# A change to a kernel

A Trainium2 kernel in Tile. Each change is traced through the code before it is run; then its result is given, and at the end why.

## The inputs

From the reference program:

~~~python
kernel_name = 'mk_macaron_d2_jaxref_r8_3ea459'
~~~

The reference program's inputs, by name, type and shape:

~~~text
L0_attn_hidden_states: float32 [4, 512, 256]
L0_attn_Wq: float32 [256, 256]
L0_attn_Wk: float32 [256, 256]
L0_attn_Wv: float32 [256, 256]
L0_attn_Wo: float32 [256, 256]
L0_ffn_wq_gate: int32 [704, 256]
L0_ffn_s_gate: float32 [704]
L0_ffn_wq_up: int32 [704, 256]
L0_ffn_s_up: float32 [704]
L0_ffn_wq_down: int32 [256, 704]
L0_ffn_s_down: float32 [256]
L1_attn_Wq: float32 [256, 256]
L1_attn_Wkv: float32 [256, 128]
L1_attn_Wo: float32 [256, 256]
L1_attn_bo: float32 [256]
L1_ffn_w1: float32 [704, 256]
L1_ffn_w2: float32 [704, 256]
L1_ffn_w3: float32 [256, 704]
~~~

## The kernel

This version passes the check below.

~~~python
from contextlib import ExitStack
import numpy as np
import concourse.bass as bass
import concourse.tile as tile
from concourse import mybir
from concourse.masks import make_identity
from concourse._compat import with_exitstack
F32 = mybir.dt.float32
FR = mybir.dt.float32r
BF = mybir.dt.bfloat16
I32 = mybir.dt.int32
AF = mybir.ActivationFunctionType
ALU = mybir.AluOpType
AX = mybir.AxisListType
PSUM = bass.MemoryType.PSUM
NB = 4
T = 512
NC = 4
D = 256
HID = 704
NMT = 11
EPS_LN = 1e-5
EPS_Q = 1e-8
PLAN = {
    "lnw": 0.048, "dw": 0.02, "va": -3.2452, "w1": (3.5346, 5.1402, 5.179, 5.8036), "la": 9.696, "lo": 16.587,
    "F000": (-4.7797, -3.9955, 0.5991, 0.6131), "F010": (-2.4824, -1.3829, 0.446, 0.02),
    "F020": (-1.3638, -1.0988, 0.2537, 0.02), "F030": (0.0651, 4.5821, 0.553, 0.052),
    "F001": (5.7086, 7.3629, 0.5108, 0.546), "F100": (8.4238, 9.8336, 0.177, -0.008),
    "F011": (10.2798, 11.4356, 0.4612, -0.091), "F110": (12.5985, 13.3474, 0.4119, 0),
    "F021": (13.7131, 15.2214, 0.181, 0.6814), "F120": (16.1663, 17.4558, 0.1237, 0.057),
    "F031": (17.7281, 19.4342, 0.1794, 0.3572), "F130": (20.6779, 21.4536, 0.097, 0.191),
    "F101": (22.2195, 24.7748, 0.25, 0.0563), "F111": (25.133, 28.5272, 0.2253, 0.8704),
    "F121": (30.2389, 31.997, 0.3174, 0.35), "F131": (32.8792, 33.14, 0.45, -0.035),
    "q": (-5.5246, -4.6753, -4.4543, -3.8, -3.9803, -3.4013),
    "q0": (-2.587, -2.298, -2.236, -1.8988, -1.881, -2.3788),
    "q1": (-0.8449, -0.4249, -0.5049, 0.0611, -0.5218, 0.7637), "fill0": -1.2442, "fill": 0.044,
    "p1": (0.0032, 1.0032), "p10": (-1.1381, -0.5831), "p11": (-0.4778, -0.4629), "p2": (-0.017, 0.963),
    "post": (4.1284, 4.1912), "f2": 0.0459,
}
NEG = -1e30
AFTER = mybir.DependencyInfo(mybir.DependencyClass.Sync, mybir.DependencyReason.DATA)
FLOOR = -3e38
NMM, NSC, NOV = 3, 4, 1
NP, NTMP, NRT, NH, NH5 = 6, 4, 4, 5, 1
VS = 17
@with_exitstack
def macaron(ctx, tc, x, gu0, wd0, s0, sd0, wa0, wq1, wkv1, wo1, bo1, gu1, wd1,
            cs, krow, qrow, out):
    nc = tc.nc
    V, S, G, PE, SY = nc.vector, nc.scalar, nc.gpsimd, nc.tensor, nc.sync
    con = ctx.enter_context(tc.tile_pool(name="con", bufs=1))
    wrk = ctx.enter_context(tc.tile_pool(name="wrk", bufs=2))
    drp = ctx.enter_context(tc.tile_pool(name="drp", bufs=2, space=bass.MemoryType.DRAM))
    pmm = ctx.enter_context(tc.tile_pool(name="pmm", bufs=NMM, space=PSUM))
    psc = ctx.enter_context(tc.tile_pool(name="psc", bufs=NSC, space=PSUM))
    pov = ctx.enter_context(tc.tile_pool(name="pov", bufs=NOV, space=PSUM))
    X = [con.tile([128, NC, D], F32, name=f"X{b}") for b in range(NB)]
    def load_x(b):
        for c2 in range(2) if b == 0 else ():
            SY.dma_start(X[b][:, 2 * c2:2 * c2 + 2], x[b, 256 * c2:256 * c2 + 256].rearrange("(c p) d -> p c d", p=128))
        if b:
            SY.dma_start(X[b], x[b].rearrange("(c p) d -> p c d", p=128))
    load_x(0)
    wtile = con.tile([128, T], BF, name="wtile")
    V.memset(wtile, 0.0)
    warm = con.tile([128, 1], F32, name="warm")
    G.memset(warm, 0.0)
    S.activation(warm, warm, AF.Silu)
    ident = con.tile([128, 128], F32, name="ident")
    make_identity(nc, ident)
    identb = con.tile([128, 128], BF, name="identb")
    V.tensor_copy(identb, ident)
    mask = con.tile([128, T], BF, name="mask")
    G.memset(mask, 0.0)
    G.affine_select(mask[:, T - 128:T], mask[:, T - 128:T], pattern=[[-1, 128]], compare_op=ALU.is_ge,
                    fill=NEG, base=0, channel_multiplier=1)
    maskT = con.tile([128, 128], BF, name="maskT")
    G.memset(maskT, 0.0)
    G.affine_select(maskT, maskT, pattern=[[1, 128]], compare_op=ALU.is_ge, fill=NEG,
                    base=0, channel_multiplier=-1)
    pw = con.tile([128, NC], F32, name="pw")
    G.memset(pw, -0.5)
    pw_ = pov.tile([128, T], F32, tag="o", name="pwarm")
    for i in range(16):
        PE.matmul(pw_, wtile[:, 0:128], wtile, start=True, stop=True)
    GU = [con.tile([128, 2, 2, HID], FR, name=f"GU{i}") for i in range(2)]
    WD = [con.tile([128, 6, D], FR, name=f"WD{i}") for i in range(2)]
    s0t = con.tile([128, 12], F32, name="s0t")
    sgh = con.tile([128, 6], F32, name="sgh")
    sgu = con.tile([128, 6], F32, name="sgu")
    su2 = con.tile([128, 6], F32, name="su2")
    sdt = con.tile([128, D], F32, name="sdt")
    H2 = HID // 2
    def shift(i, dst, w):
        if i:
            S.activation(dst, w, AF.Copy, bias=-128.0)
        else:
            V.tensor_scalar(dst, w, -128.0, None, ALU.add)
    def load_ffn0():
        for h in range(2):
            for k in range(2):
                for i in range(2):
                    w = wrk.tile([128, T], I32, tag=("hh", "hl")[i], name=f"gus{k}{i}{h}", bufs=NH)[:, 0:H2]
                    (SY if i else S).dma_start(w, gu0[:, k, i, h * H2:h * H2 + H2])
                    shift(i, GU[0][:, k, i, h * H2:h * H2 + H2], w)
        SY.dma_start(s0t, s0)
        SY.dma_start(sdt, sd0.rearrange("(o d) -> o d", o=1).to_broadcast([128, D]))
        V.tensor_scalar(sgh, s0t[:, 0:6], 0.5, None, ALU.mult)
        V.tensor_scalar(su2, s0t[:, 6:12], 2.0, None, ALU.mult)
        V.tensor_tensor(sgu, s0t[:, 0:6], s0t[:, 6:12], ALU.mult)
        G.tensor_scalar(sdt, sdt, 0.25, None, ALU.mult)
        for k in range(3):
            w = wrk.tile([128, 2, D], I32, tag="P", name=f"wds{k}", bufs=NP)
            SY.dma_start(w, wd0[:, 2 * k:2 * k + 2])
            shift(0, WD[0][:, 2 * k:2 * k + 2], w)
    ab = con.tile([128, 12], F32, name="absum")
    sm = con.tile([128, 4], F32, name="abs3")
    thr = con.tile([128, 6], F32, name="thr")
    def ffn1_pieces():
        for i in range(2):
            for k in range(2):
                for h in range(2):
                    yield i, gu1[:, k, i, h * H2:h * H2 + H2], GU[1][:, k, i, h * H2:h * H2 + H2]
        for j in range(3):
            yield 2, wd1[:, 2 * j:2 * j + 2], WD[1][:, 2 * j:2 * j + 2]
    def piece(src, nm):
        n = int(np.prod(src.shape[1:]))
        w = wrk.tile([128, T], F32, tag="tmp", name=nm, bufs=NTMP)[:, 0:n]
        if len(src.shape) == 3:
            w = w.rearrange("p (k d) -> p k d", d=D)
        SY.dma_start(w, src)
        return w
    def load_ffn1():
        def sums(n, i, src):
            def f():
                if n == 0:
                    G.memset(ab, 0.0)
                w = piece(src, f"ws{n}")
                for k, v in enumerate([w] if n < 10 else [w[:, 0], w[0:64, 1]]):
                    S.activation(v, v, AF.Abs, accum_out=ab[0:v.shape[0], n + k:n + k + 1])
            return f
        def level():
            V.tensor_reduce(sm[:, 0:2], ab[:, 0:8].rearrange("p (i n) -> p i n", i=2), AX.X, ALU.add)
            V.tensor_reduce(sm[:, 2:3], ab[:, 8:12], AX.X, ALU.add)
            pg = pmm.tile([128, 512], F32, tag="mm", name="pgam")
            ones = wrk.tile([128, T], F32, tag="tmp", name="ones", bufs=NTMP)[:, 0:128]
            G.memset(ones, 1.0)
            PE.matmul(pg[:, 0:3], ones, sm[:, 0:3], start=True, stop=True)
            V.tensor_scalar(thr[:, 0:3], pg[:, 0:3], 1.0 / (HID * D), EPS_Q, ALU.mult, ALU.add)
            V.tensor_scalar(thr[:, 3:6], thr[:, 0:3], -0.5, None, ALU.mult)
            V.tensor_scalar(thr[:, 0:3], thr[:, 0:3], 0.5, None, ALU.mult)
        def quant(n, i, src, dst):
            def f():
                w = piece(src, f"wq{n}")
                G.tensor_scalar(dst, w, thr[:, 3 + i:4 + i], None, ALU.is_lt)
                V.scalar_tensor_tensor(dst, w, thr[:, i:i + 1], dst.bitcast(F32), ALU.is_gt, ALU.subtract)
            return f
        ps = list(ffn1_pieces())
        return ([sums(n, i, s) for n, (i, s, d) in enumerate(ps)] + [level] +
                [quant(n, i, s, d) for n, (i, s, d) in enumerate(ps)])
    def split(dst, src):
        S.copy(dst[0], src)
        G.tensor_tensor(dst[1], src, dst[0].bitcast(F32), ALU.subtract)
    cst = con.tile([128, 2, T], F32, name="cst")
    bot = con.tile([128, D], F32, name="bot")
    WA = {}
    ws0 = []
    def fetch_attn0(hs):
        if 0 in hs:
            SY.dma_start(cst, cs)
        for h in hs:
            w = wrk.tile([128, 2, D], F32, tag="P", name=f"wa0s{h}", bufs=NP)
            SY.dma_start(w, wa0[:, h])
            ws0.append(w)
    def load_attn0():
        WA[0] = []
        for h in range(4):
            if h == 3:
                fetch_attn0((3,))
            w = ws0[h]
            d = con.tile([128, 2, 2, D], FR, tag=f"wa{h}", name=f"wa0{h}", bufs=1)
            split([d[:, i] for i in range(2)], w)
            WA[0].append(d)
    def load_attn1(hs):
        if not WA.get(1):
            WA[1] = [None] * 4
            SY.dma_start(bot, bo1.rearrange("(o d) -> o d", o=1).to_broadcast([128, D]))
        for h in hs:
            src, n = ((wq1, D), (wkv1, 128), None, (wo1, D))[h]
            w = piece(src, f"w1s{h}") if n == D else wrk.tile([128, T], F32, tag="tmp", name=f"w1s{h}", bufs=NTMP)
            if n != D:
                w = w[:, 0:2 * n].rearrange("p (k d) -> p k d", d=n)
                SY.dma_start(w, src)
            d = con.tile([128, 2, 2, n], FR, tag=f"wa{h}", name=f"wa1{h}", bufs=1)
            split([d[:, i] for i in range(2)], w)
            WA[1][h] = d
    Qs = [con.tile([128, 4, T], BF, name=f"Qs{i}") for i in range(4)]
    Ks = [con.tile([128, 4, T], BF, name=f"Ks{i}") for i in range(4)]
    VA = [con.tile([128, NC, 16 * VS + 16], F32, name=f"VA{i}") for i in range(2)]
    def va_pads():
        for v in VA:
            G.memset(v, 0.0)
            G.memset(v[:, :, 0:16 * VS].rearrange("p c (h e) -> p c h e", e=VS)[:, :, :, 16:17], 1.0)
    def layernorm(b, tag, xt, nb, first=False, halves=False):
        o = {}
        xn = [None] * NC
        def stats(c0, n):
            mv = wrk.tile([128, NC, 2], F32, tag="mv", name=f"mv{tag}{c0}")[:, 0:n]
            rs = o["rs"] = wrk.tile([128, NC], F32, tag="rs", name=f"rs{tag}{c0}")[:, 0:n]
            for i in range(n):
                bs = wrk.tile([128, 6], F32, tag="bs", name=f"bs{tag}{c0 + i}", bufs=4)
                V.bn_stats(bs, X[b][:, c0 + i])
                V.bn_aggr(mv[:, i], bs)
            V.tensor_scalar(rs, mv[:, :, 1], EPS_LN, None, ALU.add)
            mr = o["mr"] = wrk.tile([128, NC], F32, tag="mr", name=f"mr{tag}{c0}")[:, 0:n]
            if not first:
                V.tensor_scalar(mr, mv[:, :, 0], -1.0, None, ALU.mult)
            G.tensor_tensor(rs, rs, pw[:, 0:n], ALU.pow)
            if not first:
                G.tensor_tensor(mr, mr, rs, ALU.mult)
            o["mv"] = mv
        def half(c2):
            def f():
                cs2 = range(2 * c2, 2 * c2 + 2)
                if c2 == 0:
                    o["h"] = wrk.tile([128, 2, T], FR, tag=xt + "h", name=f"xh{tag}", bufs=nb)
                    o["l"] = wrk.tile([128, 2, T], FR, tag=xt + "l", name=f"xl{tag}", bufs=nb)
                if first or halves:
                    stats(2 * c2, 2)
                elif c2 == 0:
                    stats(0, NC)
                mv, rs, mr = o["mv"], o["rs"], o["mr"]
                for c in cs2:
                    i = c % 2 if first or halves else c
                    xn[c] = wrk.tile([128, D], F32, tag="xn", name=f"xn{tag}{c}", bufs=4)
                    if first:
                        V.tensor_scalar(xn[c], X[b][:, c], mv[:, i, 0:1], rs[:, i:i + 1], ALU.subtract, ALU.mult)
                    else:
                        S.activation(xn[c], X[b][:, c], AF.Identity, bias=mr[:, i:i + 1], scale=rs[:, i:i + 1])
                p = pmm.tile([128, 2, D], F32, tag="mm", name=f"lt{tag}{c2}")
                for k in range(2):
                    for c in cs2:
                        PE.transpose(p[:, k, c % 2 * 128:c % 2 * 128 + 128], xn[c][:, k * 128:(k + 1) * 128], ident)
                xh = o["h"][:, :, 256 * c2:256 * c2 + 256]
                S.copy(xh, p)
                V.tensor_tensor(o["l"][:, :, 256 * c2:256 * c2 + 256], p, xh.bitcast(F32), ALU.subtract)
            return f
        return [half(0), half(1)], o
    def ffn(L, b, tag, last=False, big=False, first=False):
        th, xo = layernorm(b, tag, "xf", 1, first)
        ho = {}
        def mtile(m):
            if big:
                p = psc.tile([128, T], F32, tag="s", name=f"p{tag}_{m}")
            else:
                p = pmm.tile([128, T], F32, tag="mm", name=f"p{tag}_{m}")
            n = 0
            for xx in (xo["h"], xo["l"]):
                for k in range(2):
                    w = GU[L][:, k].rearrange("p i h -> p (i h)")
                    PE.matmul(p, w[:, m:m + 128], xx[:, k], start=n == 0, stop=n == 3)
                    n += 1
            return p
        def act(i):
            def f():
                if i < 5:
                    hh = ho["h", i] = wrk.tile([128, T], FR, tag="hh", name=f"hh{tag}{i}", bufs=NH)
                    hl = ho["l", i] = wrk.tile([128, T], FR, tag="hl", name=f"hl{tag}{i}", bufs=NH)
                else:
                    h5 = ho["h", 5] = wrk.tile([128, T], FR, tag="h5", name=f"h5{tag}", bufs=NH5)
                if i < 5:
                    pg = mtile(128 * i)
                    pu = mtile(768 + 128 * i)
                    r = 128
                    g, u = pg, pu
                else:
                    p = mtile(640)
                    r = 64
                    g, u = p[0:64], p[64:128]
                t = wrk.tile([128, T], F32, tag="tmp", name=f"t{tag}_{i}", bufs=NTMP)[0:r]
                h = wrk.tile([128, T], F32, tag="tmp", name=f"h{tag}_{i}", bufs=NTMP)[0:r]
                if L == 0 and big:
                    S.activation(t, g, AF.Silu, scale=s0t[0:r, i:i + 1])
                    V.scalar_tensor_tensor(h, t, su2[0:r, i:i + 1], u, ALU.mult, ALU.mult)
                elif L == 0:
                    S.activation(t, g, AF.Tanh, scale=sgh[0:r, i:i + 1])
                    V.scalar_tensor_tensor(t, t, 1.0, g, ALU.add, ALU.mult)
                    if i < 5:
                        S.activation(h, u, AF.Copy, scale=sgu[:, i:i + 1])
                        G.tensor_tensor(h, t, h, ALU.mult)
                    else:
                        V.scalar_tensor_tensor(h, t, sgu[0:r, i:i + 1], u, ALU.mult, ALU.mult)
                else:
                    S.activation(t, g, AF.Tanh, scale=0.5)
                    V.scalar_tensor_tensor(h, t, 1.0, u, ALU.add, ALU.mult)
                if i < 5:
                    S.copy(hh, h)
                    (V if big and i % 2 or (first or last and big) and i > 2 else G).tensor_tensor(hl, h, hh.bitcast(F32), ALU.subtract)
                else:
                    S.copy(h5[0:64], h)
                    V.tensor_tensor(h5[64:128], h, h5[0:64].bitcast(F32), ALU.subtract)
            return f
        def down(c2):
            def f():
                p = pmm.tile([128, 2, D], F32, tag="mm", name=f"d{tag}_{c2}")
                for cc in range(2):
                    c = 2 * c2 + cc
                    ts = slice(c * 128, (c + 1) * 128)
                    lst = [("h", 5)] + [("h", i) for i in range(5)] + [("l", i) for i in range(5)]
                    for n, (l, i) in enumerate(lst):
                        PE.matmul(p[:, cc], ho[l, i][:, ts], WD[L][:, i], start=n == 0, stop=n == 10)
                xv = X[b][:, 2 * c2:2 * c2 + 2]
                if L == 0:
                    t = wrk.tile([128, 2, D], F32, tag="tmp", name=f"dt{tag}_{c2}", bufs=NTMP)
                    V.tensor_tensor(t, p, sdt.unsqueeze(1).to_broadcast([128, 2, D]), ALU.mult)
                    (V if first else G).tensor_tensor(xv, xv, t, ALU.add)
                else:
                    V.scalar_tensor_tensor(xv, p, 0.25, xv, ALU.mult, ALU.add)
                if last:
                    SY.dma_start(out[b, 256 * c2:256 * c2 + 256].rearrange("(c p) d -> p c d", p=128), xv)
            return f
        return th, [act(i) for i in ((0, 1, 2, 5, 3, 4) if first else (5, 0, 1, 2, 3, 4))], [down(0), down(1)]
    def attn(L, b, tag):
        quick = L == 0 and b == 0
        th, xo = layernorm(b, tag, "xa", 1, halves=quick)
        va = VA[b % 2]
        mr = 96 if L == 0 else 105
        def W(j):
            return [WA[L][j][:, i] for i in range(2)]
        def proj(j, m0, M, nm):
            w = W(j)
            p = pmm.tile([128, T], F32, tag="mm", name=nm)
            n = 0
            for i, xx in ((0, xo["h"]), (1, xo["h"]), (0, xo["l"])):
                for k in range(2):
                    PE.matmul(p[0:M], w[i][:, k, m0:m0 + M], xx[:, k], start=n == 0, stop=n == 5)
                    n += 1
            return p[0:M]
        def tmp(nm):
            return wrk.tile([128, T], F32, tag="rt", name=nm + tag, bufs=NRT)
        def parts(src, dr, nm, own=False, up=False, fast=False):
            M = src.shape[0]
            h, m, l = (2, 1, 0) if up else (0, 1, 2)
            pt = wrk.tile([128, 3, T], BF, tag="tb", name=nm + tag, bufs=2)[128 - M:128]
            r = src if own else tmp(nm + "r")[0:M]
            S.copy(pt[:, h], src)
            V.tensor_tensor(r, src, pt[:, h], ALU.subtract)
            S.copy(pt[:, m], r)
            (V if fast else G).tensor_tensor(pt[:, l], r, pt[:, m], ALU.subtract)
            SY.dma_start(dr.rearrange("i d h t -> (d h) i t"), pt)
        def fill(dst, dr, h0, which):
            ds = dr.rearrange("i d h t -> d i h t")[:, :, h0:h0 + 4]
            for r, q, k in ((0, 0, (1, 3)), (32, (1, 3), 2), (64, (0, 2), (0, 2))):
                i = q if which == "q" else k
                src = ds[:, i[0]:i[1]] if isinstance(i, tuple) else ds[:, i:i + 1].to_broadcast([16, 2, 4, T])
                SY.dma_start(dst[r:r + 32], src)
        def dram(nh, nm):
            return drp.tile([3, 16, nh, T], BF, tag=f"dr{nm}{nh}", name=f"dr{nm}{tag}")
        drs = {}
        def fills(g):
            def f():
                if b == 0:
                    kconst(g)
                fill(Qs[g], drs["q"], 4 * g, "q")
                if L == 0:
                    fill(Ks[g], drs["k"], 4 * g, "k")
                elif g == 0:
                    fill(Ks[b % 2], drs["k"], 0, "k")
            return f
        def rope(j, which):
            def f():
                pa = proj(j, 0, 128, f"pa{which}{tag}")
                pb = proj(j, 128, 128, f"pb{which}{tag}")
                t1, t2, t3, t4 = [tmp(f"r{which}{i}") for i in range(4)]
                cos, sin = cst[:, 0], cst[:, 1]
                V.tensor_tensor(t1, pa, cos, ALU.mult)
                V.tensor_tensor(t4, pa, sin, ALU.mult)
                V.tensor_tensor(t2, pb, sin, ALU.mult)
                V.tensor_tensor(t3, pb, cos, ALU.mult)
                G.tensor_tensor(t1, t1, t2, ALU.subtract)
                (V if quick else G).tensor_tensor(t3, t3, t4, ALU.add)
                dr = dram(16, which)
                parts(t1, dr[:, 0:8], f"ra{which}", True, which == "k")
                parts(t3, dr[:, 8:16], f"rc{which}", True, which == "k", quick)
                drs[which] = dr
            return f
        def q1():
            dr = dram(16, "q")
            for j in range(2):
                parts(proj(0, j * 128, 128, f"pq{j}{tag}"), dr[:, 8 * j:8 * j + 8], f"q{j}")
            drs["q"] = dr
        def k1():
            dr = dram(4, "k")
            kv = tmp("kv")
            S.copy(kv, proj(1, 0, 128, f"pk{tag}"))
            parts(kv[64:128], dr, "k", True, True)
            drs["k"] = dr
            p = pmm.tile([128, NC, 64], F32, tag="mm", name=f"pv{tag}")
            for c in range(NC):
                PE.transpose(p[:, c], kv[0:64, c * 128:(c + 1) * 128], ident[0:64, 0:64])
            dv = va[:, :, 0:4 * VS].rearrange("p c (h e) -> p c h e", e=VS)
            S.copy(dv[:, :, :, 0:16], p.rearrange("p c (h e) -> p c h e", e=16))
        def kconst(i):
            if L == 0:
                SY.dma_start(Ks[i][96:98], krow[6:8].unsqueeze(1).to_broadcast([2, 4, T]))
            else:
                if i < 2:
                    SY.dma_start(Ks[i][96:107], krow.unsqueeze(1).to_broadcast([11, 4, T]))
                SY.dma_start(Qs[i][96:105], qrow[:, 4 * i:4 * i + 4])
        def vproj(c2):
            def f():
                p = pmm.tile([128, 2, D], F32, tag="mm", name=f"pv{c2}{tag}")
                for cc in range(2):
                    ts = slice((2 * c2 + cc) * 128, (2 * c2 + cc + 1) * 128)
                    n = 0
                    for i, xx in ((0, xo["h"]), (1, xo["h"]), (0, xo["l"])):
                        for k in range(2):
                            PE.matmul(p[:, cc], xx[:, k, ts], W(2)[i][:, k], start=n == 0, stop=n == 5)
                            n += 1
                dv = va[:, 2 * c2:2 * c2 + 2, 0:16 * VS].rearrange("p c (h e) -> p c h e", e=VS)
                S.copy(dv[:, :, :, 0:16], p.rearrange("p c (h e) -> p c h e", e=16))
            return f
        def kst(g):
            return Ks[g] if L == 0 else Ks[b % 2]
        def pass1(g):
            Q, K = Qs[g], kst(g)
            mo = {}
            def unit(c, hs, N):
                def f():
                    if c == 0:
                        mo[0] = wrk.tile([128, 4, NC], F32, tag="mx", name=f"mx{g}{tag}")
                    mx = mo[0]
                    p = psc.tile([128, T], F32, tag="s", name=f"s1_{g}{c}{hs[0]}{tag}")
                    st = N
                    for i, h in enumerate(hs):
                        PE.matmul(p[:, i * st:i * st + N], Q[0:mr, h, c * 128:(c + 1) * 128],
                                  K[0:mr, h, 0:N], start=True, stop=True)
                    for i, h in enumerate(hs):
                        pi = p[:, i * st:i * st + N]
                        V.tensor_tensor_reduce(pi, pi, mask[:, T - N:T], 1.0, FLOOR, ALU.add, ALU.max,
                                               mx[:, h, c:c + 1])
                return f
            def fin():
                mx = mo[0]
                wide = wtile[:, 128 * g:128 * g + 128]
                mh = wide[:, 0:32].rearrange("p (l h c) -> p l h c", l=2, h=4)
                V.tensor_scalar(mh[:, 0], mx, -1.0, None, ALU.mult)
                V.scalar_tensor_tensor(mh[:, 1], mx, -1.0, mh[:, 0], ALU.mult, ALU.subtract)
                pt = pmm.tile([128, T], BF, tag="mm", name=f"mt{g}{tag}")
                PE.transpose(pt[:, 0:128], wide, identb)
                mt = wrk.tile([32, 128], BF, tag="mt", name=f"mts{g}{tag}")
                V.tensor_copy(mt, pt[0:32, 0:128])
                SY.dma_start(Q[mr:mr + 2], mt)
            us = [unit(0, (0, 1, 2, 3), 128), unit(1, (0, 1), 256), unit(1, (2, 3), 256)]
            us += [unit(c, (h,), 128 * (c + 1)) for c in (2, 3) for h in range(4)]
            return us, fin
        co = {}
        def pass2(g):
            Q, K = Qs[g], kst(g)
            nr = mr + 2
            o = [None]
            def steep(h):
                return L == 1 and g == 0 and h == 0
            pt = {}
            def expo(kc, hs):
                def f():
                    N = T - 128 * kc
                    n = len(hs)
                    P = wrk.tile([128, T], F32, tag="P", name=f"P{g}{kc}{hs[0]}{tag}", bufs=NP)
                    P = P[:, 0:n * N].rearrange("p (h n) -> p h n", h=n)
                    p = psc.tile([128, T], F32, tag="s", name=f"s2_{g}{kc}{hs[0]}{tag}")
                    for i, h in enumerate(hs):
                        PE.matmul(p[:, i * N:i * N + N], K[0:nr, h, kc * 128:(kc + 1) * 128],
                                  Q[0:nr, h, kc * 128:T], start=True, stop=not steep(h))
                        if steep(h):
                            PE.matmul(p[:, i * N:i * N + 128], identb, maskT, start=False, stop=True)
                        pt[kc, h] = P[:, i]
                    pt["last"] = S.activation(P, p[:, 0:n * N].rearrange("p (a n) -> p a n", n=N), AF.Exp, scale=0.25)
                    if not steep(hs[-1]):
                        pt["last"] = G.affine_select(P[:, :, 0:128], P[:, :, 0:128], pattern=[[0, n], [1, 128]],
                                                     compare_op=ALU.is_ge, fill=0.0, base=0, channel_multiplier=-1)
                return f
            def pv(kc):
                def f():
                    if kc == 0:
                        o[0] = pov.tile([128, T], F32, tag="o", name=f"o{g}{tag}")
                    with tc.high_priority(20):
                        for h in range(4):
                            hv = 4 * g + h if L == 0 else h
                            m = PE.matmul(o[0][32 * h:32 * h + 32, kc * 128:T], va[:, kc, hv * VS:hv * VS + 32],
                                          pt[kc, h], start=kc == 0, stop=kc == 3)
                            if kc < 3 and h < 3:
                                tc.add_manual_dep(m.ins if hasattr(m, "ins") else m, (pt["last"].ins if hasattr(pt["last"], "ins") else pt["last"]).name, AFTER, reason="side by side")
                return f
            us = []
            for kc in range(NC):
                n = (1, 1, 2, 4)[kc]
                us += [expo(kc, tuple(range(h, h + n))) for h in range(0, 4, n)] + ([pv(kc)] if kc < 2 else [])
            us += [pv(2), pv(3)]
            ot = [None]
            def evac():
                ot[0] = wrk.tile([128, T], F32, tag="oT", name=f"oT{g}{tag}", bufs=1)
                S.copy(ot[0], o[0])
            def fin():
                if g == 0:
                    co["c"] = wrk.tile([128, NC, D], F32, tag="ctx", name=f"ctx{tag}", bufs=1)
                ctxt, oT = co["c"], ot[0]
                pt = pmm.tile([128, NC, 4, 32], F32, tag="mm", name=f"ot{g}{tag}")
                for c in range(NC):
                    PE.transpose(pt[:, c].rearrange("p i e -> p (i e)"), oT[:, c * 128:(c + 1) * 128], ident)
                ri = wrk.tile([128, NC, 4, 1], F32, tag="ri", name=f"ri{g}{tag}")
                V.reciprocal(ri, pt[:, :, :, 16:17])
                V.tensor_tensor(ctxt[:, :, 64 * g:64 * g + 64].rearrange("p c (i e) -> p c i e", e=16),
                                pt[:, :, :, 0:16], ri.to_broadcast([128, NC, 4, 16]), ALU.mult)
            return us + [evac], fin
        def ctr(k):
            def f():
                if k == 0:
                    co["h"] = wrk.tile([128, 2, T], FR, tag="ch", name=f"ch{tag}", bufs=1)
                    co["l"] = wrk.tile([128, 2, T], FR, tag="cl", name=f"cl{tag}", bufs=1)
                ctxt, ch, cl = co["c"], co["h"], co["l"]
                p = pmm.tile([128, T], F32, tag="mm", name=f"ct{k}{tag}")
                for c in range(NC):
                    PE.transpose(p[:, c * 128:(c + 1) * 128], ctxt[:, c, k * 128:(k + 1) * 128], ident)
                S.copy(ch[:, k], p)
                V.tensor_tensor(cl[:, k], p, ch[:, k].bitcast(F32), ALU.subtract)
            return f
        def oproj(c2):
            def f():
                p = pmm.tile([128, 2, D], F32, tag="mm", name=f"po{c2}{tag}")
                for cc in range(2):
                    ts = slice((2 * c2 + cc) * 128, (2 * c2 + cc + 1) * 128)
                    n = 0
                    for i, xx in ((0, co["h"]), (1, co["h"]), (0, co["l"])):
                        for k in range(2):
                            PE.matmul(p[:, cc], xx[:, k, ts], W(3)[i][:, k], start=n == 0, stop=n == 5)
                            n += 1
                xv = X[b][:, 2 * c2:2 * c2 + 2]
                if L == 1:
                    G.tensor_tensor(xv, xv, bot.unsqueeze(1).to_broadcast([128, 2, D]), ALU.add)
                V.tensor_tensor(xv, xv, p, ALU.add)
            return f
        pre = [list(th), [rope(1, "k"), vproj(0), vproj(1)] if L == 0 else [k1]]
        pre[0] += [rope(0, "q")] if L == 0 else [q1]
        if quick:
            pre = [list(th) + [rope(1, "k")], [rope(0, "q"), vproj(0), vproj(1)]]
        return dict(pre=pre, fills=fills, pass1=pass1, pass2=pass2,
                    post=[ctr(0), ctr(1), oproj(0), oproj(1)])
    load_ffn0()
    load_x(1)
    fetch_attn0((0, 1, 2))
    for b in range(2, NB):
        load_x(b)
    plan = []
    def put(t0, t1, fs):
        for i, f in enumerate(fs):
            plan.append((t0 + (t1 - t0) * i / len(fs), f))
    def ff(L, b, s, big=0):
        key = f"F{L}{b}{s}"
        t0, t1, dl, dd = PLAN[key]
        ln, act, down = ffn(L, b, f"f{L}{s}{b}", last=(L == 1 and s == 1), big=bool(big), first=key == "F000")
        put(t0 - dl, t0 - dl + PLAN["lnw"], ln)
        put(t0, t1, act)
        put(t1 + dd, t1 + dd + PLAN["dw"], down)
    for b in range(NB):
        for L in range(2):
            for s in range(2):
                ff(L, b, s, big=(L, b, s) in ((0, 0, 0), (0, 1, 0), (1, 3, 1)))
    put(PLAN["va"], PLAN["va"], [va_pads, load_attn0])
    at = [attn(n // 4, n % 4, f"a{n // 4}{n % 4}") for n in range(8)]
    w1 = load_ffn1()
    put(PLAN["w1"][0], PLAN["w1"][1], w1[:12])
    put(PLAN["w1"][2], PLAN["w1"][3], w1[12:])
    put(PLAN["la"], PLAN["la"], [lambda: load_attn1((0, 1))])
    put(PLAN["lo"], PLAN["lo"], [lambda: load_attn1((3,))])
    for n in range(8):
        a = at[n]
        q = PLAN[f"q{n}"] if f"q{n}" in PLAN else [4 * n + v for v in PLAN["q"]]
        put(q[0], q[1], a["pre"][0][:2])
        put(q[2], q[3], a["pre"][0][2:])
        put(q[4], q[5], a["pre"][1])
        for g in range(4):
            s = 4 * n + g
            f0 = PLAN["fill0"] + .01 * g if n == 0 else s - 3 + PLAN["fill"]
            put(f0, f0, [a["fills"](g)])
            u, fin = a["pass1"](g)
            o = PLAN[f"p1{s}"] if s < 2 else [s - 2 + v for v in PLAN["p1"]]
            put(o[0], o[1], u + [fin])
            u, fin = a["pass2"](g)
            put(s + PLAN["p2"][0], s + PLAN["p2"][1], u)
            put(s + PLAN["p2"][1] + PLAN["f2"], 0, [fin])
        put(4 * n + PLAN["post"][0], 4 * n + PLAN["post"][1], a["post"])
    plan.sort(key=lambda e: e[0])
    for _, f in plan:
        f()
def _chunks(w, k):
    return np.ascontiguousarray(w.reshape(k, 128, w.shape[1]).transpose(1, 0, 2))
def _gate_up(wg, wu):
    return np.stack([_chunks(wg.T, 2), np.roll(_chunks(wu.T, 2), 64, axis=2)], axis=2)
def _down(wd):
    w = wd.T
    return _chunks(np.concatenate([w, w[640:704]], axis=0), 6)
def _parts(v):
    out = []
    v = v.astype(np.float32).astype(np.float64)
    for _ in range(3):
        m, e = np.frexp(v)
        out.append(np.ldexp(np.rint(m * 256.0) / 256.0, e).astype(np.float32))
        v = v - out[-1]
    return out
def kernel(**inputs):
    import concourse.bacc as _bacc
    from ml_dtypes import bfloat16 as BF16
    from concourse.bass_utils import run_bass_kernel_spmd as _run
    I = {k: np.asarray(v) for k, v in inputs.items()}
    wg, wu, wd = I["L0_ffn_wq_gate"], I["L0_ffn_wq_up"], I["L0_ffn_wq_down"]
    s0 = np.zeros((128, 12), np.float32)
    for i, s in enumerate((I["L0_ffn_s_gate"], I["L0_ffn_s_up"])):
        for m in range(6):
            v = s[128 * m:128 * m + 128]
            s0[:len(v), 6 * i + m] = v
    perm = np.array([h * 16 + e for e in range(16) for h in range(16)])
    kperm = np.array([g * 16 + e for e in range(16) for g in range(4)])
    wa0 = np.stack([
        _chunks(I["L0_attn_Wq"].T[:, perm], 2),
        _chunks(I["L0_attn_Wk"].T[:, perm], 2),
        _chunks(I["L0_attn_Wv"].T, 2),
        _chunks(I["L0_attn_Wo"].T, 2)], axis=1)
    wkv = I["L1_attn_Wkv"]
    wq1, wo1 = _chunks(I["L1_attn_Wq"][:, perm], 2), _chunks(I["L1_attn_Wo"], 2)
    wkv1 = _chunks(np.concatenate([wkv[:, 64:], wkv[:, kperm]], axis=1), 2)
    half = np.arange(0, 16, 2, dtype=np.float32) / np.float32(16)
    inv = (np.float32(1.0) / np.power(np.float32(10000.0), half)).astype(np.float32)
    fr = np.arange(T, dtype=np.float32)[None, :] * inv[:, None]
    cs = np.stack([np.repeat(np.cos(fr), 16, axis=0), np.repeat(np.sin(fr), 16, axis=0)], axis=1).astype(np.float32)
    start = 2.0 ** (-2.0 ** (-(np.log2(16) - 3.0)))
    slopes = np.array([start ** (i + 1) for i in range(16)], np.float32)
    pos = np.arange(T, dtype=np.float32)
    one = np.ones(T, np.float32)
    hi, lo = (pos >= 256).astype(np.float32), pos % 256
    krow = np.stack([hi, hi, hi, lo, lo, lo, one, one, one, one, one])
    s4 = 4.0 * slopes[:, None].astype(np.float64) * np.ones((1, T))
    qrow = np.stack(_parts(256.0 * s4) + _parts(s4) + _parts(-s4 * pos))
    ins = {
        "x": I["L0_attn_hidden_states"],
        "gu0": _gate_up(wg, wu), "wd0": _down(wd), "s0": s0, "sd0": I["L0_ffn_s_down"],
        "wa0": wa0, "wq1": wq1, "wkv1": wkv1, "wo1": wo1, "bo1": I["L1_attn_bo"],
        "gu1": _gate_up(I["L1_ffn_w1"], I["L1_ffn_w2"]), "wd1": _down(I["L1_ffn_w3"]),
        "cs": cs, "krow": krow.astype(BF16), "qrow": qrow.astype(BF16),
    }
    nc = _bacc.Bacc("TRN2", target_bir_lowering=False, num_devices=1)
    arrays, args = {}, []
    for name, a in ins.items():
        a = np.ascontiguousarray(a)
        arrays[f"in_{name}_dram"] = a
        args.append(nc.dram_tensor(f"in_{name}_dram", a.shape, mybir.dt.from_np(a.dtype),
                                   kind="ExternalInput").ap())
    args.append(nc.dram_tensor("out_0_dram", (NB, T, D), F32, kind="ExternalOutput").ap())
    with tile.TileContext(nc, schedule_with_timeline_sim=True) as tc:
        macaron(tc, *args)
    r = _run(nc, [arrays], core_ids=[0])
    return r.results[0]["out_0_dram"]
~~~

## The check

Each version is built for the chip and then run in the instruction-level simulator with its race detector on. The run must end, and the outputs must be finite and agree with the reference within bounds. A version can fail by a data race, a semaphore race, a deadlock, NaN or inf, wrong values, a read of memory that it has not written, or a refusal by the build. The simulator fills memory that was never written with NaN and refuses most reads of bytes that still belong to an earlier tile. Tile gives a tile its slot at its first write; tiles of one tag take their slots in the order in which the code first writes them, while other ready work may be reordered; a deadlock over slots is found when the kernel is built.

## Change 1, to the kernel above

~~~diff
--- before.py
+++ after.py
@@ -158,29 +158,32 @@
         ps = list(ffn1_pieces())
         return ([sums(n, i, s) for n, (i, s, d) in enumerate(ps)] + [level] +
                 [quant(n, i, s, d) for n, (i, s, d) in enumerate(ps)])
-    def split(dst, src):
-        S.copy(dst[0], src)
+    def split(dst, src, eng=None):
+        if eng is None:
+            S.copy(dst[0], src)
+        else:
+            eng.tensor_copy(dst[0], src)
         G.tensor_tensor(dst[1], src, dst[0].bitcast(F32), ALU.subtract)
     cst = con.tile([128, 2, T], F32, name="cst")
     bot = con.tile([128, D], F32, name="bot")
     WA = {}
-    ws0 = []
+    ws0 = {}
     def fetch_attn0(hs):
-        if 0 in hs:
-            SY.dma_start(cst, cs)
         for h in hs:
             w = wrk.tile([128, 2, D], F32, tag="P", name=f"wa0s{h}", bufs=NP)
             SY.dma_start(w, wa0[:, h])
-            ws0.append(w)
+            ws0[h] = w
+            if h == 0:
+                SY.dma_start(cst, cs)
     def load_attn0():
-        WA[0] = []
-        for h in range(4):
+        WA[0] = [None] * 4
+        for h in (1, 0, 2, 3):
             if h == 3:
                 fetch_attn0((3,))
             w = ws0[h]
             d = con.tile([128, 2, 2, D], FR, tag=f"wa{h}", name=f"wa0{h}", bufs=1)
-            split([d[:, i] for i in range(2)], w)
-            WA[0].append(d)
+            split([d[:, i] for i in range(2)], w, None if h == 3 else G)
+            WA[0][h] = d
     def load_attn1(hs):
         if not WA.get(1):
             WA[1] = [None] * 4
@@ -247,10 +250,10 @@
             return f
         return [half(0), half(1)], o
     def ffn(L, b, tag, last=False, big=False, first=False):
-        th, xo = layernorm(b, tag, "xf", 1, first)
+        th, xo = layernorm(b, tag, "xf", 1, first, last and big)
         ho = {}
         def mtile(m):
-            if big:
+            if big and not (first or last):
                 p = psc.tile([128, T], F32, tag="s", name=f"p{tag}_{m}")
             else:
                 p = pmm.tile([128, T], F32, tag="mm", name=f"p{tag}_{m}")
@@ -319,7 +322,35 @@
                 if last:
                     SY.dma_start(out[b, 256 * c2:256 * c2 + 256].rearrange("(c p) d -> p c d", p=128), xv)
             return f
-        return th, [act(i) for i in ((0, 1, 2, 5, 3, 4) if first else (5, 0, 1, 2, 3, 4))], [down(0), down(1)]
+        dp = {}
+        def down_tile(i, n):
+            def f():
+                for l in ("h", "l")[:1 + (i < 5)]:
+                    for c in range(NC):
+                        if n == 0:
+                            dp[c] = psc.tile([128, T], F32, tag="s", name=f"d{tag}_{c}")[:, 0:D]
+                        PE.matmul(dp[c], ho[l, i][:, c * 128:c * 128 + 128], WD[L][:, i],
+                                  start=n == 0 and l == "h", stop=n == 5 and (l == "l" or i == 5))
+            return f
+        def down_end(c):
+            def f():
+                xv = X[b][:, c]
+                if L == 0:
+                    t = wrk.tile([128, T], F32, tag="tmp", name=f"dt{tag}_{c}", bufs=NTMP)[:, 0:D]
+                    V.tensor_tensor(t, dp[c], sdt, ALU.mult)
+                    V.tensor_tensor(xv, xv, t, ALU.add)
+                else:
+                    V.scalar_tensor_tensor(xv, dp[c], 0.25, xv, ALU.mult, ALU.add)
+                if last:
+                    SY.dma_start(out[b, 128 * c:128 * c + 128], xv)
+            return f
+        od = (0, 1, 2, 5, 3, 4) if first else (5, 0, 1, 2, 3, 4)
+        if big and (first or last):
+            us = [act(od[0])]
+            for n in range(1, 6):
+                us += [act(od[n]), down_tile(od[n - 1], n - 1)]
+            return th, us, [down_tile(od[5], 5)] + [down_end(c) for c in range(NC)]
+        return th, [act(i) for i in od], [down(0), down(1)]
     def attn(L, b, tag):
         quick = L == 0 and b == 0
         th, xo = layernorm(b, tag, "xa", 1, halves=quick)
@@ -547,8 +578,9 @@
         return dict(pre=pre, fills=fills, pass1=pass1, pass2=pass2,
                     post=[ctr(0), ctr(1), oproj(0), oproj(1)])
     load_ffn0()
+    fetch_attn0((1,))
     load_x(1)
-    fetch_attn0((0, 1, 2))
+    fetch_attn0((0, 2))
     for b in range(2, NB):
         load_x(b)
     plan = []
~~~

### Trace

**Step 1. The diff by hunk.**
- `split` gains `eng`; with G, the high part is written by `eng.tensor_copy`.
- `ws0` becomes a dict. `fetch_attn0` loads `cst` after head-matrix 0.
- `load_attn0` runs h in (1, 0, 2, 3), with G for all but 3. Tags: `P` (6 slots), `wa{h}` (1 slot each).
- `ffn` passes `last and big` as `halves` to `layernorm`. `mtile` takes `pmm` for the first and last big FFN.
- New `down_tile(i, n)` and `down_end(c)` use four `psc` tiles `dp[c]`, tag `s`. For big and (first or last) there are 11 act units and 5 down units.
- The weight fetch becomes (1,), then `load_x(1)`, then (0, 2).

**Step 2. `split` on G.** Is the new operand legal? `d[:, i]` is FR [128,2,256] in SBUF, and `w` is F32 [128,2,256] in SBUF, with no PSUM operand. G already writes FR through `G.tensor_tensor(dst[1], ...)`. The subtraction reads `dst[0]` on the same engine, and Tile tracks that read after write. Whatever rounding the copy applies, the low part is taken from the stored high part, so the sum is preserved. Closed.

**Step 3. The dict and the `P` slots.** First writes with tag `P` are wds0, wds1, wds2, wa0s1, wa0s0, wa0s2: six tiles for NP = 6. The seventh, wa0s3, is fetched in `load_attn0` after h = 1, 0, 2 have been split. It needs a free slot, such as that of wds0, whose only reader is `shift`, already in the code. `ws0[1]`, `ws0[0]`, `ws0[2]` are set before the plan runs, and `ws0[3]` is set by `fetch_attn0((3,))` just before `w = ws0[h]`. `cst` is loaded when h == 0, in the call `(0, 2)`, ahead of any rope unit. `WA[0][h] = d` keeps each index right. No deadlock and no missing key here.

**Step 4. `layernorm` with halves for F131.** half(0) calls `stats(0, 2)` and half(1) calls `stats(2, 2)`. In each, `i = c % 2` indexes mv, rs and mr of width 2. `first` is False, so `mr` is computed and the S path reads `mr[:, i:i+1]`, i in 0..1. All of it is written first. Tags mv, rs and mr have two slots each, and the two halves use one per call. Good.

**Step 5. PSUM space and slots.** The pools still hold 3 + 4 + 1 = 8 banks. `dp[c]` takes all four `psc` slots. Does another `s` tile come between? For F000 the acts start at -4.7797 and the down part begins at -3.9955 + 0.6131 = -3.3824. The next `s` users are F010 at -2.4824 and pass1 from -1.1381. For F131 they run from 32.8792; the last pass2 (s = 31) ends by 31.963. No other tile asks for a slot while the four are held. The `pmm` tiles `pg` and `pu` are released by each act. No slot cycle.

**Step 6. Shapes and flags of `down_tile`.** The stationary operand is `ho[l, i][:, c*128:c*128+128]`, [128,128]; the moving one is `WD[L][:, i]`, [128,256]; the output is [128,256] fp32 in its own bank. `start` holds only for n == 0 and l == "h", once per bank. With i = 5 first (F131), only "h" runs, matching the packed `h5`. In F000, n = 0 is i = 0, whose "l" accumulates. Each bank holds a single group, so no `first_mm` clears another group's bits. These flags are right if the calls run in the order n = 0..5.

**Step 7. Do the calls run in that order in F000?** There are 11 units over 0.7842: us[10] = `down_tile(od[4], 4)` at -4.7797 + 0.7129 = -4.0668. The down list starts at -3.3824. The order holds, and each `down_end` follows every matmul of its bank.

**Step 8. The same question in F131.** `PLAN["F131"]` = (32.8792, 33.14, 0.45, -0.035), and the diff leaves PLAN alone. `dd` is negative, so the down part starts before t1, at 33.14 - 0.035 = 33.105.
- The old list had six acts, the last at 32.8792 + 0.2608·5/6 = 33.0965, before 33.105.
- The new list has eleven units. us[9] = `act(od[5])` lies at 32.8792 + 0.2608·9/11 = 33.0926. us[10] = `down_tile(od[4], 4)` lies at 32.8792 + 0.2608·10/11 = 33.1163.
- The down list has five units over `dw` = 0.02, a step of 0.004: `down_tile(od[5], 5)` 33.105, `down_end(0)` 33.109, `down_end(1)` 33.113, `down_end(2)` 33.117, `down_end(3)` 33.121.

`plan.sort(key=lambda e: e[0])` then gives: act(4), down_tile(4, 5), down_end(0), down_end(1), down_tile(3, 4), down_end(2), down_end(3).

So `down_end(0)` and `down_end(1)` are traced before the matmuls of hidden tile 3 into `dp[0]` and `dp[1]`.

**Step 9. What that does.** Tile derives dependencies from the trace order. `V.scalar_tensor_tensor(xv, dp[c], 0.25, xv, ...)` for c = 0 and 1 depends on the matmuls traced so far. The later matmuls of tile 3 become writes after that read and wait for it. It is an ordered access, so no race. `out[3, 0:256]` is sent without hidden units 384..511, in both high and low parts. The late matmuls carry start = False after a stop. The Trainium skill's PSUM page says `last_mm` behaves as 0x0, so on a chip they simply add; there, for c = 2 and 3 the sum is complete and right.

**Step 10. Is the loss large?** Layer 1 weights are ternary values (-1, 0, 1), and `down_end` adds 0.25 times the sum with no small scale. 128 of 704 hidden units are absent, near a fifth of the terms, for half the tokens of batch 3. The FFN sum over many ±1 weights is large beside X. The values stay finite, with an error far beyond rounding.

**Step 11. Remaining places.** `act(4)` at 33.0926 precedes `down_tile(4, 5)`, so `ho["h", 4]` exists. `dp` is filled at n = 0. `out[b, 128*c:128*c+128]` is [128,256], as is `xv`. In F000, `sdt` [128,256] matches `dp[c]`. F010 is big but neither first nor last, so it keeps its old path.

**Step 12. Weighing.** Space, slots, operands and the F000 order close. The sort in F131 places two readers ahead of a contribution they need, on every schedule, since the scheduler obeys the traced dependencies. Nothing earlier should stop the build or raise a race. The forecast is finite, wrong output in tokens 0..255 of batch 3.

Verdict before the run: it gives wrong values (chance of passing: 3 in 100).

### Result

The version read memory that it had not written, or went out of bounds.

~~~text
RuntimeError: Attempt to read data for psum tensor df000_0_282 (id: 12) accessed memory that's potentially conflicting with
  - df000_0_274 (line 331, id: 8)
~~~

## Trying a fix

The message names two tiles called df000_0: the reader df000_0_282 (id 12) and the holder df000_0_274 (id 8), allocated at line 331, the new `psc.tile` in `down_tile`. In F000, `od[0]` is 0, so the n = 0 call runs both "h" and "l". The test `if n == 0` allocates on both passes: four tiles, then four more, which fits ids 8 and 12. The "l" matmul has start False, so it accumulates into a fresh tile whose bytes still belong to the first. One tile per c must serve the whole group; testing l == "h", as `start` does, supplies that. F131 escapes, since i = 5 runs only "h". Its separate order fault, steps 8 and 9, needs the down part after 33.1163; its PLAN offset is the one place.

~~~diff
--- before.py
+++ after.py
@@ -31,5 +31,5 @@
     "F031": (17.7281, 19.4342, 0.1794, 0.3572), "F130": (20.6779, 21.4536, 0.097, 0.191),
     "F101": (22.2195, 24.7748, 0.25, 0.0563), "F111": (25.133, 28.5272, 0.2253, 0.8704),
-    "F121": (30.2389, 31.997, 0.3174, 0.35), "F131": (32.8792, 33.14, 0.45, -0.035),
+    "F121": (30.2389, 31.997, 0.3174, 0.35), "F131": (32.8792, 33.14, 0.45, 0),
     "q": (-5.5246, -4.6753, -4.4543, -3.8, -3.9803, -3.4013),
     "q0": (-2.587, -2.298, -2.236, -1.8988, -1.881, -2.3788),
@@ -328,5 +328,5 @@
                 for l in ("h", "l")[:1 + (i < 5)]:
                     for c in range(NC):
-                        if n == 0:
+                        if n == 0 and l == "h":
                             dp[c] = psc.tile([128, T], F32, tag="s", name=f"d{tag}_{c}")[:, 0:D]
                         PE.matmul(dp[c], ho[l, i][:, c * 128:c * 128 + 128], WD[L][:, i],
~~~

Allocation now coincides with the start matmul, so each bank has one tile and one group, filling the four psc slots exactly. In F131 the down part starts at 33.14, after the last act unit at 33.1163, so every hidden tile is summed before `down_end` reads it. The four held slots meet no other s request in either window. What remains is a fault in the G copies or elsewhere that the build error hid; that seems unlikely. Chance of passing: 88 in 100.

The patched version passed the check.

The pass confirms that one allocation per column ends the refused read; it was not run on a chip. The patch cures the fault. The PLAN hunk was not run alone; it gives up F131's early down part. "its PLAN offset is the one place" is false: the end time 33.14 could change instead; with 33.3 the last unit of `us` would lie at 33.262 and the down part would start at 33.265. "the build error" is false too: the simulator refused the read.

## Why change 1 failed

A matmul without start that continues a group opened by a start matmul must go to the tile that this start matmul wrote. A new tile holds no sum of its own, and the check refuses most reads of bytes that still belong to an earlier tile, this one included. Before the change, `down` made `p` once, ahead of its matmul loops, so allocation could not repeat within a group.

On a chip the Trainium skill's PSUM page says a matmul without `first_mm` adds where the bit is set: if each new tile landed on the same column's old bank, the sum would be right by luck. The message prints the pairing for column 0 alone; for the other columns it is not printed, and a different pairing would mix columns.

The trace in hindsight. Step 6 went wrong. It stated "`start` holds only for n == 0 and l == "h", once per bank" and "Each bank holds a single group", but never set that beside `if n == 0:`, which guards the allocation just above the matmul. Step 5 counted four `s` tiles where F000 asks for eight, and step 11 repeated this with "`dp` is filled at n = 0". Step 12 then closed space and slots and said that nothing earlier should stop the version, so its forecast of a finite, wrong output named another fault than the one that the run met.

The second fault, in step 8, recounts correctly: 33.105 lies before 33.1163. The failing run did not report it. The patched version moves `dd` from -0.035 to 0, so the down part starts at 33.14, after the last unit. No run had the old offset together with the cured allocation, so what the second fault gives was not seen.

To carry over. When a tile is allocated inside a loop under a condition, compare that condition with the one that sets `start` on the first matmul, and run the first trip through every inner pass for each ordering the code can choose.
